# A change to a kernel

A Trainium2 kernel in raw Bass. Each change is traced through the code before it is run; then its result is given, and at the end why.

## The inputs

The reference program's inputs, by name, type and shape:

~~~text
x: float32 [1, 512, 512]
ctx_1024: float32 [1, 8192, 512]
itok_BxS_0_4095: int32 [1, 512]
itok_BxS2_1_4095: int32 [1, 8192]
L0_xattn_W_q: float32 [512, 512]
L0_xattn_b_q: float32 [512]
L0_xattn_W_kv: float32 [512, 1024]
L0_xattn_b_kv: float32 [1024]
L0_xattn_W_o: float32 [512, 512]
L0_xattn_b_o: float32 [512]
L0_attn_w_qkv: float32 [512, 1536]
L0_attn_w_o: float32 [512, 512]
L0_attn_log_scale: float32 [16]
L0_ffn_router_w: float32 [32, 512]
L0_ffn_router_bias: float32 [32]
L0_ffn_gate_w: float32 [32, 128, 512]
L0_ffn_up_w: float32 [32, 128, 512]
L0_ffn_down_w: float32 [32, 512, 128]
L0_ffn_sgate_w: float32 [512, 512]
L0_ffn_sup_w: float32 [512, 512]
L0_ffn_sdown_w: float32 [512, 512]
~~~

## The kernel

This version passes the check below. Parts that the changes do not touch are left out, as marked.

~~~python
import math
from contextlib import ExitStack
import concourse.bass as bass
from concourse import mybir
F32 = mybir.dt.float32
F32R = mybir.dt.float32r
I32 = mybir.dt.int32
ALU = mybir.AluOpType
ACT = mybir.ActivationFunctionType
AX = mybir.AxisListType.X
T = 512
D = 512
NKEY = 8192
NCH = 16
NE = 36
SCALE = 1.0 / math.sqrt(32.0)
EPS = 1e-5
MAGIC = 12582912.0
INV2PI = 0.15915494309189535
P2A = 6.28125
P2B = 0.0019350051879882812
P2C = 3.019915981956753e-07
HALF_PI = 1.5707963267948966
NEG = -1.0e30
class Engine:
    def __init__(self, e, sem):
        self.e, self.sem, self.n, self.seen = e, sem, 0, {}
    def wait(self, *marks):
        for m in marks:
            if m is None:
                continue
            if isinstance(m, list):
                self.wait(*m)
                continue
            sem, value = m
            if self.seen.get(id(sem), 0) < value:
                self.e.wait_ge(sem, value)
                self.seen[id(sem)] = value
    def sig(self, ins):
        self.n += 1
        ins.then_inc(self.sem, 1)
        return (self.sem, self.n)
    def last(self):
        return (self.sem, self.n) if self.n else None
class Lane:
    def __init__(self, sem):
        self.sem, self.n = sem, 0
    def dma(self, q, out, in_):
        out, in_ = (a.bitcast(F32) if a.dtype == F32R else a for a in (out, in_))
        q.e.dma_start(out, in_).then_inc(self.sem, 16)
        self.n += 16
        return (self.sem, self.n)
def build(nc, A, out):
    top = ExitStack()
    with top:
        def sem(name):
            return top.enter_context(nc.semaphore(name))
        PE = Engine(nc.tensor, sem("pe_done"))
        DV = Engine(nc.vector, sem("dve_done"))
        AC = Engine(nc.scalar, sem("act_done"))
        PL = Engine(nc.gpsimd, sem("pool_done"))
        SP = Engine(nc.sync, sem("sp_done"))
        lanes = []
        def lane(name):
            lanes.append(Lane(sem(name)))
            return lanes[-1]
        def stack():
            st = ExitStack()
            def sb(name, shape, dt=F32):
                return st.enter_context(nc.sbuf_tensor(name, shape, dt))
            return st, sb
        def barrier(but=()):
            marks = [x.last() for x in (PE, DV, AC, PL)] + [(l.sem, l.n) for l in lanes if l.n and l not in but]
            for x in (PE, DV, AC, PL, SP):
                x.wait(marks)
        def split(src, hi, lo, ready, free=None, lo_engine=None):
            AC.wait(ready, free)
            m = AC.sig(nc.scalar.copy(hi, src))
            x = lo_engine or DV
            x.wait(ready, free, m)
            return x.sig(x.e.tensor_tensor(lo, src, hi.bitcast(F32), ALU.subtract))
        def mm3(o, lh, ll, rh, rl, nk, first=True, last=True, between=None):
            for k in range(nk):
                for i, (a_, b_) in enumerate(((lh, rh), (lh, rl), (ll, rh))):
                    ins = nc.tensor.matmul(o, a_(k), b_(k), start=first and k + i == 0,
                                           stop=last and k == nk - 1 and i == 2)
                    if between and k + i < nk + 1:
                        between()
            return ins
        kscr = nc.dram_tensor("kscr", (4, NCH, 2, 128, 512), F32, kind="Internal").ap()
        vscr = nc.dram_tensor("vscr", (4, NCH, 128, 512), F32, kind="Internal").ap()
        cscr = nc.dram_tensor("cscr", (8, 2, 2, 16, 2, 512), F32, kind="Internal").ap()
        qscr = nc.dram_tensor("qscr", (4, 128, 4, 512), F32, kind="Internal").ap()
        wscr = nc.dram_tensor("wscr", (NE, 512), F32, kind="Internal").ap()
        PS = top.enter_context(nc.psum_tensor("PS", [128, 8, 512], F32))
        base, sbp = stack()
        ident = sbp("ident", [128, 128])
        cst = sbp("cst", [128, 48])
        ones = sbp("ones", [128, 32])
        X = sbp("X", [128, 4, 512])
        st6 = sbp("st6", [128, 4, 6])
        mv = sbp("mv", [128, 4, 2])
        rstd = sbp("rstd", [128, 4])
        epst = sbp("epst", [128, 1])
        hpi = sbp("hpi", [128, 1])
        l_c = lane("l_const")
        l_a = lane("l_a")
        l_b = lane("l_b")
        l_w = lane("l_w")
        t_const = l_c.dma(SP, ident[:, :], A["c_ident"])
        t_const = l_c.dma(SP, cst[:, :], A["cst"])
        t_ones = DV.sig(nc.vector.memset(ones[:, :], 1.0))
        DV.sig(nc.vector.memset(hpi[:, :], HALF_PI))
        t_eps = DV.sig(nc.vector.memset(epst[:, :], EPS))
        def warm(n, bank):
            for i in range(n):
                nc.tensor.matmul(PS[:, bank, 0:128], ident[:, :], ident[:, :], start=True, stop=True)
        def normalize(src, xn, t, ready):
            DV.wait(ready)
            m = DV.sig(nc.vector.bn_stats(st6[:, t, :], src[:, t, :]))
            DV.wait(m)
            m = DV.sig(nc.vector.bn_aggr(mv[:, t, :], st6[:, t, :]))
            AC.wait(m, t_eps)
            m = AC.sig(nc.scalar.activation(rstd[:, t:t + 1], mv[:, t, 1:2], ACT.Sqrt, bias=epst[:, 0:1]))
            DV.wait(m)
            m = DV.sig(nc.vector.reciprocal(rstd[:, t:t + 1], rstd[:, t:t + 1]))
            DV.wait(m)
            return DV.sig(nc.vector.tensor_scalar(xn[:, t, :], src[:, t, :], mv[:, t, 0:1], rstd[:, t:t + 1],
                                                  ALU.subtract, ALU.mult))
        def transpose_tile(xn, hT, lT, t, ready):
            PE.wait(ready, t_const)
            for c in range(4):
                ins = nc.tensor.transpose(PS[:, 4 + t, c * 128:(c + 1) * 128], xn[:, t, c * 128:(c + 1) * 128], ident[:, :])
            cols = slice(t * 128, (t + 1) * 128)
            return split(PS[:, 4 + t, :].rearrange("p (c n) -> p c n", c=4), hT[:, :, cols], lT[:, :, cols], PE.sig(ins))
        def transpose_split(blk, hT, lT, ready, free=None):
            PE.wait(ready, t_const, free)
            tr = []
            for c in range(4):
                for t in range(4):
                    ins = nc.tensor.transpose(PS[:, c, t * 128:(t + 1) * 128], blk(t, c), ident[:, :])
                tr.append(PE.sig(ins))
            done = []
            for c in range(4):
                done.append(split(PS[:, c, :], hT[:, c, :], lT[:, c, :], tr[c], free))
            return done
        cross, sbc = stack()
        nm = sbc("nm", [128, 16, 4])
        R = [sbc(f"R{i}", [128, 4, 512], F32R) for i in range(4)]
        cs2 = sbc("cs2", [128, 2, 4, 512])
        two, sbt = stack()
        Wh = sbt("Wh", [128, 4, 1024], F32R)
        Wl = sbt("Wl", [128, 4, 1024], F32R)
        khd = [sbt(f"khd{i}", [128, 4, 768], F32R) for i in range(2)]
        kh = [x_[:, :, 0:512] for x_ in khd]
        kl = sbt("kl", [128, 4, 512], F32R)
        qe = sbt("qe", [128, 4, 512])
        s1, sb1 = stack()
        mpart = sb1("mpart", [128, 16, 4, NCH])
        qh = sb1("qh", [128, 4, 512], F32R)
        ql = sb1("ql", [128, 4, 512], F32R)
        rel = [sb1(f"rel{i}", [128, 2, 2, 256]) for i in range(2)]
        l_q = lane("l_q")
        def write_parts(q, ln, parts, first=0):
            for i, p_ in enumerate(parts):
                m_ = ln.dma(q, qscr[first + i], p_[:, :, :])
            return m_
        def Qs(p_, ix, cols=slice(0, 512)):
            x_ = (Wh, Wl)[ix // 8]
            o_ = ix % 8 * 512
            return x_[p_, o_ // 1024, o_ % 1024 + cols.start:o_ % 1024 + cols.stop]
        s1b, sbx = stack()
        y = [sbx(f"y{i}", [128, 4, 512]) for i in range(1)]
        yh, yl = R[0:2], R[2:4]
        kr = [sbx(f"kr{i}", [128, 4, 512]) for i in range(2)]
        ks, vo = cs2[:, 0, :, :], [cs2[:, 1, :, :]]
        cs = [sbx(f"cs{i}", [128, 2, 512]) for i in range(2)]
        ang = sbx("ang", [128, 1536])
        nn = sbx("nn", [128, 1536])
        cosv = sbx("cosv", [128, 1536])
        sinv = sbx("sinv", [128, 1536])
        wq, wk, wv, xn, qsw = ks, vo[0], kr[1], qe, kr[1]
# ... lines 183 to 188 left out
        def load_input(c):
            return l_y.dma(SP, y[0][:, :, :], A["y"][c].rearrange("p (k n) -> p k n", k=4))
# ... lines 191 to 198 left out
        t_wv = l_wv.dma(SP, wv[:, :, :], wkv_[:, :, 512:1024])
        PE.wait(t_const)
        warm(40, 7)
        DV.wait(tp, t_const)
        m = DV.sig(nc.vector.tensor_copy(ang[:, :], posi))
        DV.wait(m)
# ... lines 205 to 210 left out
        for part in (P2A, P2B, P2C):
# ... lines 212 to 221 left out
        t_sin = AC.sig(nc.scalar.activation(sinv[:, :], ang[:, :], ACT.Sin))
        AC.wait(m, t_eps)
        AC.sig(nc.scalar.activation(cosv[:, :], cosv[:, :], ACT.Sin, scale=-1.0, bias=hpi[:, 0:1]))
        AC.wait(t_sin)
        t_cs = AC.sig(nc.scalar.mul(nn[:, 0:1024], sinv[:, 0:1024], -1.0))
        SP.wait(t_cs)
# ... lines 228 to 231 left out
        t_cscr = [(l.sem, l.n) for l in l_t]
# ... lines 233 to 248 left out
        def query_input():
            PE.wait(t_n)
            for t in range(4):
                for c in range(4):
                    ins = nc.tensor.transpose(PS[:, t, c * 128:(c + 1) * 128], xn[:, t, c * 128:(c + 1) * 128], ident[:, :])
                cols = slice(t * 128, (t + 1) * 128)
                t_q.append(split(PS[:, t, :].rearrange("p (c n) -> p c n", c=4), xh[:, :, cols], xl[:, :, cols], PE.sig(ins)))
        def project_queries():
            PE.wait(t_q, t_wqs)
            for g in range(4):
                o = PS[:, (4, 5, 0, 1)[g], :]
                ins = mm3(o, lambda k: wqh[:, k, g * 128:(g + 1) * 128], lambda k: wql[:, k, g * 128:(g + 1) * 128],
                          lambda k: xh[:, k, :], lambda k: xl[:, k, :], 4)
                m_ = PE.sig(ins)
                AC.wait(m_)
                ev.append(AC.sig(nc.scalar.activation(qe[:, g, :], o, ACT.Identity, bias=cst[:, 8 + g:9 + g])))
                if g == 0:
                    ev_sign.append(AC.sig(nc.scalar.activation(sinq, sinv[:, 1024:1536], ACT.Copy, scale=cst[:, 20:21])))
            return m_
        ev_sign, qrot, qhm = [], {}, {}
        def rotate_query(g):
            z, x_ = qsw[:, g, :], qe[:, g, :]
            DV.wait(ev[g], ev_sign, t_wvs)
            m_ = DV.sig(nc.vector.stream_shuffle(z, x_, halves))
            DV.wait(m_)
            a = DV.sig(nc.vector.tensor_tensor(x_, x_, cosq, ALU.mult))
            b_ = DV.sig(nc.vector.tensor_tensor(z, z, sinq, ALU.mult))
            DV.wait(a, b_)
            qrot[g] = DV.sig(nc.vector.tensor_tensor(x_, x_, z, ALU.add))
        def query_high(g):
            AC.wait(qrot[g])
            qhm[g] = AC.sig(nc.scalar.copy(qh[:, g, :], qe[:, g, :]))
        def query_low():
            DV.wait(qhm[3], qrot[3])
            t_ql = DV.sig(nc.vector.tensor_tensor(ql[:, :, :], qe[:, :, :], qh[:, :, :].bitcast(F32), ALU.subtract))
            SP.wait(qhm[3], t_ql)
            qout.append(write_parts(SP, l_q, (qh, ql)))
        qout = []
        l_cs = [lane(f"l_cs{i}") for i in range(2)]
        l_ko = lane("l_ko")
        l_lo = lane("l_lo")
        l_vo = lane("l_vo")
        yin, yhm, ylm, csm = {}, {}, {}, {}
        k_use, kh_out, kl_out, v_out, khm, khd_m, kl_m = {}, {}, {}, {}, {}, {}, {}
        kev, ropes = {}, {}
        halves = [(i + 16) % 32 for i in range(32)]
        maxfree, cycle, half = [None] * 3, [0], {}
        bank = [0, [None, None]]
        slot, events = [0], {}
        def at_slot(n, fn, *a_):
            events.setdefault(n, []).append((fn, a_))
        def tick():
            for fn, a_ in events.pop(slot[0], []):
                fn(*a_)
            slot[0] += 1
        def load_y(c):
            if c < NCH:
                SP.wait(yhm.get(c - 1), ylm.get(c - 1))
                yin[c] = load_input(c)
        def load_cs(c):
            if c < NCH:
                SP.wait(ropes.get((c - 2, 3)))
                for r in range(0, 128, 32):
                    csm[c] = l_cs[c % 2].dma(SP, cs[c % 2][r:r + 32, :, :],
                                             cscr[c // 2, c % 2].rearrange("s f t n -> (s f) t n"))
        def y_high(c, k):
            AC.wait(yin[c], k_use.get(c - 2))
            yhm[c] = AC.sig(nc.scalar.copy(yh[c % 2][:, k, :], y[0][:, k, :]))
        def y_low(c):
            PL.wait(yin[c], k_use.get(c - 2), yhm[c])
            ylm[c] = PL.sig(nc.gpsimd.tensor_tensor(yl[c % 2][:, :, :], y[0][:, :, :], yh[c % 2][:, :, :].bitcast(F32),
                                                    ALU.subtract))
            load_y(c + 1)
        def rope(c, g):
            x, z, ct = kr[c % 2][:, g, :], ks[:, g, :], cs[c % 2]
            DV.wait(kev[c][g], t_wqs, ropes.get((c - 1, g)))
            m = DV.sig(nc.vector.stream_shuffle(z, x, halves))
            E = PL if c else DV
# ... lines 327 to 330 left out
            ropes[c, g] = E.sig(E.e.tensor_tensor(x, x, z, ALU.add))
            E.wait(ropes[c, g], max_last.get(c - 2))
            khd_m[c, g] = E.sig(E.e.tensor_tensor(khd[c % 2][:, g, 512:768], x[:, 0:256], x[:, 256:512], ALU.subtract))
            if g == 3:
                load_cs(c + 2)
        def key_high(c, g):
            x_ = khd[c % 2]
            AC.wait(ropes[c, g], max_last.get(c - 2), kh_out.get(c - 2))
            khm[c, g] = AC.sig(nc.scalar.copy(x_[:, g, 0:512], kr[c % 2][:, g, :]))
        def key_low(c):
            PL.wait(khm[c, 3], kl_out.get(c - 1), k_use[-1])
            kl_m[c] = PL.sig(nc.gpsimd.tensor_tensor(kl[:, :, :], kr[c % 2][:, :, :], kh[c % 2][:, :, :].bitcast(F32),
                                                     ALU.subtract))
            SP.wait(khm[c, 3])
            kh_out[c] = l_ko.dma(SP, kscr[:, c, 0].rearrange("g p n -> p g n"), kh[c % 2][:, :, :])
            SP.wait(kl_m[c])
            kl_out[c] = l_lo.dma(SP, kscr[:, c, 1].rearrange("g p n -> p g n"), kl[:, :, :])
        def score_pairs(c, g, qp, which, left, right):
            for t in range(2):
                qt = 2 * qp + t
                for hd in range(4):
                    rows = slice(32 * hd, 32 * hd + 32)
                    keys = slice(256, 512) if hd // 2 == which else slice(512, 768)
                    o = PS[:, 2 * (left if hd // 2 == which else right) + hd % 2, t * 256:(t + 1) * 256]
                    ins = nc.tensor.matmul(o, qh[rows, g, qt * 128:(qt + 1) * 128], khd[c % 2][rows, g, keys],
                                           start=True, stop=True)
            return PE.sig(ins)
        def relu(i, b, m):
            AC.wait(m)
            return AC.sig(nc.scalar.activation(rel[i][:, :, :, :],
                                               PS[:, 2 * b:2 * b + 2, :].rearrange("p j (t n) -> p j t n", t=2), ACT.Relu))
        def larger(c, g, qp, hp, i, b, *marks):
            DV.wait(*marks)
            for j in range(2):
                for t in range(2):
                    m = DV.sig(nc.vector.tensor_tensor_reduce(
                        out=rel[i][:, j, t, :], in0=PS[:, 2 * b + j, t * 256:(t + 1) * 256], in1=rel[i][:, j, t, :],
                        scale=1.0, scalar=NEG, op0=ALU.add, op1=ALU.max,
                        accum_out=mpart[:, 4 * (2 * hp + j) + g, 2 * qp + t, c:c + 1]))
            return m
        def maxima_1(c, i):
            g, qp = i // 2, i % 2
            r = [(cycle[0] + j) % 3 for j in range(3)]
            PE.wait(qhm[g], khm[c, g], khd_m[c, g], maxfree[r[0]], maxfree[r[1]])
            m = score_pairs(c, g, qp, 0, r[0], r[1])
            half[c, i] = r, relu(0, r[1], m)
        def maxima_2(c, i):
            g, qp = i // 2, i % 2
            r, t_r = half.pop((c, i))
            cycle[0] += 1
            PE.wait(maxfree[r[2]], t_r)
            max_last[c] = m = score_pairs(c, g, qp, 1, r[1], r[2])
            maxfree[r[2]] = t_l = relu(1, r[2], m)
            maxfree[r[1]] = larger(c, g, qp, 1, 0, r[1], m, t_r)
            maxfree[r[0]] = larger(c, g, qp, 0, 1, r[0], t_l)
        max_last = {}
        kp = [kh[0], kl, kh[1]]
        vt = [qe[:, i, :].rearrange("p (j n) -> p j n", j=4) for i in range(3)]
        l_qs = lane("l_qs")
        l_k = [lane(f"l_k{i}") for i in range(3)]
        l_v = [lane(f"l_v{i}") for i in range(3)]
        NB = 4 * NCH
        kin, vin, qk_use, pv_use = {}, {}, {}, {}
        def load_k(n):
            if n >= NB:
                return
            g, c = n // NCH, n % NCH
            i = n % 3
            SP.wait(pv_use.get(n - 3), qk_use.get(n - 3))
            for row, part in ((0, 0), (32, 0), (64, 1)):
                kin[n] = l_k[i].dma(SP, kp[i][row:row + 32, :, :], kscr[g, c, part].rearrange("(h p) n -> p h n", h=4))
            vin[n] = l_v[i].dma(SP, vt[i], vscr[g, c].rearrange("p (j n) -> p j n", j=4))
        yin[1], yhm[0], ylm[0] = t_y1, t_y0s, t_y0s
        SP.wait(t_cscr[0])
        load_cs(0)
        SP.wait(t_cscr[1])
        load_cs(1)
        PE.wait(t_wks)
        def at(u, m, fn, *a_):
            at_slot(12 * u + m, fn, *a_)
        for g, u in enumerate((4, 5, 7, 9)):
            at(u, 0, rope, 0, g)
            at(u, 1, rotate_query, g)
            at(u + 1, 4, key_high, 0, g)
            at(u + 1, 8, query_high, g)
        at(12, 0, query_low)
        for c in range(NCH):
            if c + 1 < NCH:
                d = 0 if c else 4
                for k, (u, m) in enumerate(((0, 9), (1, 4), (1, 9), (2, 4))):
                    at(8 * c + u + d, m, y_high, c + 1, k)
                at(8 * c + 2 + d, 4, y_low, c + 1)
            for g in range(4):
                if c:
                    at(8 * c + g + 1, 10, rope, c, g)
                    at(8 * c + g + 5, 4, key_high, c, g)
            at(8 * c + (8 if c else 11), 5, key_low, c)
            for i in range(8):
                n = 8 * c + i
                m = max(12 * (6 + n), 12 * 10 + 11 * n)
                at_slot(m + 2, maxima_1, c, i)
                at_slot(m + 7, maxima_2, c, i)
        for c in range(NCH):
            kev[c] = []
            for u in range(8):
                if c == 0 and u == 3:
                    query_input()
                if c == 0 and u == 4:
# ... lines 439 to 443 left out
                bank[0] += 1
                PE.wait(yhm[c], ylm[c], bank[1][b])
                H, L = yh[c % 2], yl[c % 2]
                if u < 4:
# ... lines 448 to 458 left out
                if u < 4:
                    AC.wait(kl_m.get(c - 2), list(qrot.values()) if c == 1 else None)
                    m = AC.sig(nc.scalar.activation(kr[c % 2][:, u, :], PS[:, 6 + b, :], ACT.Identity,
                                                    bias=cst[:, 12 + u:13 + u]))
                    kev[c].append(m)
                else:
                    AC.wait(v_out.get(c - 1))
                    m = AC.sig(nc.scalar.copy(vo[0][:, :, (u - 4) * 128:(u - 3) * 128],
                                              PS[:, 6 + b, :].rearrange("p (g n) -> p g n", g=4)))
                bank[1][b] = m
                tick()
            SP.wait(m)
            v_out[c] = l_vo.dma(SP, vscr[:, c].rearrange("g p n -> p g n"), vo[0][:, :, :])
        while events:
            tick()
        SP.wait(k_use[NCH - 1], qout, kh_out[NCH - 1], kl_out[NCH - 1], v_out[NCH - 1], max_last[NCH - 2])
        for i, w_ in enumerate((0, 1, 0)):
            for j, x_ in enumerate((Wh, Wl)):
                t_qst = l_qs.dma(SP, x_[32 * i:32 * i + 32, :, :].rearrange("p a b -> p (a b)")
                                 .rearrange("p (h m) -> p h m", h=2),
                                 qscr[w_].rearrange("(j h p) g n -> p j h (g n)", j=2, h=2)[:, j])
        load_k(0)
        load_k(1)
        PL.wait(max_last[NCH - 2], kh_out[NCH - 2], kl_out[NCH - 1])
        for i in range(2):
            PL.sig(nc.gpsimd.memset(kp[i][96:97, :, :].bitcast(F32), 1.0))
        DV.wait(DV.last())
        t_nm = DV.sig(nc.vector.tensor_reduce(nm[:, :, :], mpart[:, :, :, :], AX, ALU.max, negate=True))
        barrier([l_qs] + l_k + l_v)
        s1b.close()
        s1.close()
        s2, sb2 = stack()
        nmT = sb2("nmT", [16, 512], F32R)
        P = [sb2(f"P{i}", [128, 4, 512]) for i in range(4)]
        acc = [[sb2(f"acc{g}{i}", [128, 4, 512]) for i in range(2)] for g in range(2)]
        rec = sb2("rec", [128, 512])
        on = [sb2(f"on{i}", [128, 512]) for i in range(2)]
        pr2 = sb2("pr2", [128, 512])
        tm2 = sb2("tm2", [128, 512])
        n2 = sb2("n2", [128, 512])
        ex = sb2("ex", [128, 4])
        for qt in range(4):
            ins = nc.tensor.transpose(PS[0:16, 0, qt * 128:(qt + 1) * 128], nm[:, :, qt], ident[:, :])
        m = PE.sig(ins)
        warm(18, 1)
        AC.wait(m)
        t_nmT = AC.sig(nc.scalar.copy(nmT[:, :], PS[0:16, 0, :]))
        t_k1 = PL.sig(nc.gpsimd.memset(kp[2][96:97, :, :].bitcast(F32), 1.0))
        SP.wait(t_nmT)
        for j, x_ in enumerate((Wh, Wl)):
            t_qmx = l_q.dma(SP, x_[96:97, :, :], nmT[8 * j:8 * j + 8, :])
        t_pos = l_a.dma(SP, n2[:, :], A["c_pos"].to_broadcast([128, 512]))
        t_wo = l_w.dma(SP, acc[1][0][:, :, :], A["wo_x"].rearrange("(k p) n -> p k n", p=128))
        t_ex = AC.sig(nc.scalar.activation(ex[:, :], cst[:, 4:8], ACT.Exp))
        PL.wait(t_pos, t_ex, t_k1)
        def pool(ins):
            m_ = PL.sig(ins)
            PL.wait(m_)
            return m_
        pool(nc.gpsimd.tensor_scalar(pr2[:, :], n2[:, :], cst[:, 2:3], None, ALU.mult))
        for g in range(4):
            a = cs2[:, 1, g, :]
            pool(nc.gpsimd.tensor_scalar(a, pr2[:, :], ex[:, g:g + 1], None, ALU.mult))
            pool(nc.gpsimd.tensor_scalar(n2[:, :], a, INV2PI, MAGIC, ALU.mult, ALU.add))
            pool(nc.gpsimd.tensor_scalar(n2[:, :], n2[:, :], MAGIC, None, ALU.subtract))
            for part in (P2A, P2B, P2C):
                pool(nc.gpsimd.tensor_scalar(tm2[:, :], n2[:, :], part, None, ALU.mult))
                pool(nc.gpsimd.tensor_tensor(a, a, tm2[:, :], ALU.subtract))
            t_ang2 = pool(nc.gpsimd.tensor_scalar(a, a, 3.1415925, -3.1415925, ALU.min, ALU.max))
        spfree = [t_nmT, None, None]
        npair = 0
        Pfree, expm, accm = {}, {}, {}
        O, DEN = PS[:, 6, :], PS[:, 7, :]
        dfree = None
        total = NB * 4
        PE.wait(t_qst, t_qmx, t_k1, t_ones)
        accfree = [None, None]
        final = {}
        def on_pe(kt):
            return kt % 8 == 7
        def denominators(g):
            PE.wait(accm[64 * g + 62], accm[64 * g + 61])
            for i in range(2):
                for hd in range(4):
                    ins = nc.tensor.matmul(PS[32 * hd:32 * hd + 32, 7, :], ones[:, :], acc[g % 2][i][:, hd, :],
                                           start=False, stop=i == 1)
            accfree[g % 2] = final[g] = PE.sig(ins)
        def outputs(g):
            DV.wait(final[g])
            m_ = DV.sig(nc.vector.reciprocal(rec[:, :], DEN))
            DV.wait(m_, onm[g])
            free = m_
            o = on[g % 2]
            m_ = DV.sig(nc.vector.tensor_tensor(o[:, :], o[:, :], rec[:, :], ALU.mult))
            DV.wait(m_)
            m_ = DV.sig(nc.vector.tensor_scalar(o[:, :], o[:, :], cst[:, 16 + g:17 + g], None, ALU.add))
            DV.wait(m_)
            m_ = DV.sig(nc.vector.tensor_copy(R[0][:, g, :], o[:, :]))
            DV.wait(m_)
            return free, DV.sig(nc.vector.tensor_tensor(R[1][:, g, :], o[:, :], R[0][:, g, :].bitcast(F32), ALU.subtract))
        onm = {}
        def scores(p):
            s, pr = p // 2, p % 2
            n, j = s // 4, s % 4
            g = s // 64
            b = p % 3
            PE.wait(kin[n], spfree[b])
            for i in range(2):
                hd = 2 * pr + i
                ins = nc.tensor.matmul(PS[:, 2 * b + i, :], kp[n % 3][0:97, hd, j * 128:(j + 1) * 128],
                                       Qs(slice(0, 97), 4 * hd + g), start=True, stop=True)
            m = PE.sig(ins)
            if j == 3:
                qk_use[n] = m
            AC.wait(m, Pfree.get(s - 4), accm.get(s - 4))
            expm[s, pr] = spfree[b] = AC.sig(nc.scalar.activation(
                P[s % 4][:, 2 * pr:2 * pr + 2, :], PS[:, 2 * b:2 * b + 2, :], ACT.Exp, scale=SCALE))
        def add_up(s):
# ... lines 577 to 583 left out
            if nth < 2:
                DV.wait(accfree[g % 2], t_wos if g == 1 else None)
                accm[s] = DV.sig(nc.vector.tensor_copy(a[:, :, :], P[s % 4][:, :, :]))
            else:
                DV.wait(accm[before])
                accm[s] = DV.sig(nc.vector.tensor_tensor(a[:, :, :], a[:, :, :], P[s % 4][:, :, :], ALU.add))
        def values(z):
            n, j = z // 4, z % 4
            g, kt = z // 64, z % 64
            PE.wait(vin[n], expm[z, 0], expm[z, 1])
            if kt == 0:
                PE.wait(onm.get(g - 1))
            for hd in range(4):
                ins = nc.tensor.matmul(PS[32 * hd:32 * hd + 32, 6, :], vt[n % 3][:, j, 32 * hd:32 * hd + 32],
                                       P[z % 4][:, hd, :], start=kt == 0, stop=kt == 63)
            if kt == 63:
                m = PE.sig(ins)
                AC.wait(m)
                onm[g] = AC.sig(nc.scalar.copy(on[g % 2][:, :], O))
            if on_pe(kt):
                if kt == 7:
                    PE.wait(dfree)
                for hd in range(4):
                    ins = nc.tensor.matmul(PS[32 * hd:32 * hd + 32, 7, :], ones[:, :], P[z % 4][:, hd, :],
                                           start=kt == 7, stop=False)
            Pfree[z] = pv_use[n] = PE.sig(ins)
            if j == 3:
                load_k(n + 3)
        load_k(2)
        queue, turn = [], 0
# ... lines 614 to 641 left out
        W = [sbe(f"We{i}", [128, 1536]) for i in range(3)]
# ... lines 643 to 649 left out
        QK = [[sbq(f"QK{i}{w_}", [128, 4, 512], F32R) for w_ in "hl"] for i in range(2)]
        def project(extra, xn, hT, lT, between=None):
            if extra is not None:
                for qt in range(4):
                    m_ = DV.sig(nc.vector.tensor_tensor(X[:, qt, :], X[:, qt, :], extra, ALU.add))
                DV.wait(m_)
            norm, done = [], []
            for qt in range(6):
                if qt < 4:
                    PE_m = PE.sig(mm3(PS[:, qt, :], lambda k: R[0][:, k, qt * 128:(qt + 1) * 128],
                                      lambda k: R[1][:, k, qt * 128:(qt + 1) * 128],
                                      lambda k: R[2][:, k, :], lambda k: R[3][:, k, :], 4))
                    DV.wait(PE_m)
                    m_ = DV.sig(nc.vector.tensor_tensor(X[:, qt, :], X[:, qt, :], PS[:, qt, :], ALU.add))
                    norm.append(normalize(X, xn, qt, m_))
                if qt >= 4:
                    warm(6, 7)
                if qt >= 2:
                    done.append(transpose_tile(xn, hT, lT, qt - 2, norm[qt - 2]))
            return done, PE_m
# ... lines 670 to 688 left out
        l_w3 = [lane(f"l_w3{i}") for i in range(3)]
        t_w3 = [l_w3[p_].dma(SP, w3[p_][:, :, :], A["w_qkv"].rearrange("(k p) n -> p k n", p=128)[:, :, p_ * 512:(p_ + 1) * 512])
                for p_ in range(3)]
        AC.wait(t_ang2)
        m = AC.sig(nc.scalar.activation(cs2[:, 0, :, :], cs2[:, 1, :, :], ACT.Abs))
        AC.wait(m, t_eps)
        AC.sig(nc.scalar.activation(cs2[:, 1, :, :], cs2[:, 1, :, :], ACT.Sin))
        t_sin = AC.sig(nc.scalar.activation(cs2[:, 0, :, :], cs2[:, 0, :, :], ACT.Sin, scale=-1.0, bias=hpi[:, 0:1]))
        def split_w3(p_, free=None):
            return split(w3[p_][:, :, :], w3h[p_][:, :, :], w3l[p_][:, :, :], t_w3[p_], free, PL)
        t_ws = [split_w3(0)]
        t_xT, t_used = project(bo, xn2, R[0], R[1])
        t_ws += [split_w3(1), split_w3(2, t_used)]
        DV.wait(t_sin)
        t_cs2 = DV.sig(nc.vector.tensor_scalar(cs2[:, 1, :, :], cs2[:, 1, :, :], cst[:, 20:21], None, ALU.mult))
        for i in range(2):
            t_mxz = PL.sig(nc.gpsimd.memset(mxz[i][:, :, :], 0.0))
        AC.wait(t_const)
        AC.sig(nc.scalar.copy(idr[:, :], ident[:, :]))
        AC.sig(nc.scalar.activation(onr[:, :], ident[:, :], ACT.Identity, scale=0.0, bias=1.0))
        AC.wait(t_mask)
        t_mkr = AC.sig(nc.scalar.copy(mkr[:, :], mask))
        evs, hl2, rot, hi = {}, {}, {}, {}
        def rotate(part, g):
            x, y_ = qk[part][:, g, :], xsw[part][:, g, :]
            DV.wait(evs[part][g], t_cs2, t_xT)
            a_ = DV.sig(nc.vector.stream_shuffle(y_, x, halves))
            DV.wait(a_)
            a_ = DV.sig(nc.vector.tensor_tensor(x, x, cs2[:, 0, g, :], ALU.mult))
            b_ = DV.sig(nc.vector.tensor_tensor(y_, y_, cs2[:, 1, g, :], ALU.mult))
            DV.wait(a_, b_)
            rot[part, g] = DV.sig(nc.vector.tensor_tensor(x, x, y_, ALU.add))
        def parts(part, g):
            AC.wait(rot[part, g])
            hi[part, g] = AC.sig(nc.scalar.copy(QK[part][0][:, g, :], qk[part][:, g, :]))
        def low_part(part, g):
            DV.wait(hi[part, g], rot[part, g])
            hl2[part, g] = DV.sig(nc.vector.tensor_tensor(QK[part][1][:, g, :], qk[part][:, g, :],
                                                          QK[part][0][:, g, :].bitcast(F32), ALU.subtract))
# ... lines 728 to 730 left out
        turn = [0]
        def row_maxima(g, qt, hp, b):
            w = 128 * (qt + 1)
            PE.wait(hi[0, g], hi[1, g], pairfree[b], t_mkr)
            for hd in (2 * hp, 2 * hp + 1):
                nc.tensor.matmul(PS[:, 2 * b + hd % 2, 0:w], QK[0][0][rows[hd], g, qt * 128:(qt + 1) * 128],
                                 QK[1][0][rows[hd], g, 0:w], start=True, stop=False)
            for hd in (2 * hp, 2 * hp + 1):
                ins = nc.tensor.matmul(PS[:, 2 * b + hd % 2, w - 128:w], idr[:, :], mkr[:, 0:128], start=False, stop=True)
            DV.wait(PE.sig(ins), t_nmt.get(g - 2), t_mxz)
            pairfree[b] = mred[g] = DV.sig(nc.vector.tensor_reduce(
                mxz[g % 2][:, qt, 64 * hp:64 * hp + 64:32], PS[:, 2 * b:2 * b + 2, 0:w], AX, ALU.max, negate=True))
        early = [(g, qt, hp) for g in range(2) for qt in (3, 2, 1, 0) for hp in range(2)]
        def between_values():
            if slots[0] >= 18 and slots[0] % 3 == 2 and early:
                row_maxima(*early.pop(0), turn[0] % 2)
                turn[0] += 1
            slots[0] += 1
        slots = [0]
        for part in range(3):
            PE.wait(t_ws[part], t_xT)
            evs[part] = []
            for u in range(4):
                o = PS[:, (4 if part != 1 else 0) + u, :]
                if part == 2:
                    PE.wait(evs[0][u])
                    if u == 0:
                        pairfree[0], pairfree[1] = evs[1][1], evs[1][3]
# ... lines 759 to 796 left out
        def shifts(g):
            b = 2
            PE.wait(mred[g], pairfree[b])
            for qt in range(4):
                ins = nc.tensor.transpose(PS[:, 2 * b, qt * 128:(qt + 1) * 128], mxz[g % 2][:, qt, :], ident[:, :])
            t_nmt[g] = PE.sig(ins)
            AC.wait(t_nmt[g], st_use.get(g - 2))
            pairfree[b] = t_nmz[g] = AC.sig(nc.scalar.copy(nmz[g % 2][:, :], PS[:, 2 * b, :]))
# ... lines 805 to 827 left out
        def values(n):
            g, j = bursts[n]
            w = 512 - 128 * j
            PE.wait(ex2[n], oc_free.get(g - 1), pairfree[3])
            for hd in range(4):
                nc.tensor.matmul(PS[rows[hd], 6, 128 * j:512], V2[:, j, 128 * g + 32 * hd:128 * g + 32 * hd + 32],
                                 Pt[n % 3][:, hd, 0:w], start=j == 0, stop=j == 3)
            for hd in range(4):
                ins = nc.tensor.matmul(PS[rows[hd], 7, 128 * j:512], ones[:, :], Pt[n % 3][:, hd, 0:w],
                                       start=j == 0, stop=j == 3)
            pfree[n] = m = PE.sig(ins)
            if j == 3:
                AC.wait(m, t_at.get(g - 2))
                c_ = AC.sig(nc.scalar.copy(oc[g % 2][:, :], PS[:, 6, :]))
                DV.wait(m)
                r_ = DV.sig(nc.vector.reciprocal(rc[g % 2][:, :], PS[:, 7, :]))
                oc_free[g] = [c_, r_]
                DV.wait(c_, r_)
                m = DV.sig(nc.vector.tensor_tensor(oc[g % 2][:, :], oc[g % 2][:, :], rc[g % 2][:, :], ALU.mult))
                t_at[g] = split(oc[g % 2][:, :], R[0][:, g, :], R[1][:, g, :], m)
        for i, x_ in enumerate(early):
# ... lines 849 to 869 left out
        t_xT, _ = project(None, xn2, R[0], R[1])
# ... lines 871 to 892 left out
        def load_e(e):
            if e >= NE:
                return
            SP.wait(es.get(e - 3))
            win[e] = l_e[e % 3].dma(SP, W[e % 3][:, :], A["w_e"][e])
        def load_wb(e):
            if e >= NE:
                return
            SP.wait(hm.get(e - 3))
            wbin[e] = l_wb[e % 3].dma(SP, wb[e % 3][:, :], wscr[e:e + 1, :].to_broadcast([128, 512]))
        def split_e(e):
            if e < NE:
                es[e] = split(W[e % 3][:, :], Eh[e % 4][:, :], El[e % 4][:, :], win[e], dn.get(e - 4), PL)
# ... lines 906 to 954 left out
        def weights_out():
            PE.wait(t_rp)
            for t in range(4):
                ins = nc.tensor.transpose(PS[0:32, 0, t * 128:(t + 1) * 128], rp[:, t, :], ident[:, :])
            m = PE.sig(ins)
            AC.wait(m, t_wT0)
            m = AC.sig(nc.scalar.copy(wT[0:32, :], PS[0:32, 0, :]))
            SP.wait(m)
            t_ws = l_c.dma(SP, wscr, wT[:, :])
            return t_ws
        PE.wait(t_xT)
        def weigh(e):
            x = hf_[e % 2][:, :]
            DV.wait(um[e], wbin[e])
            m_ = DV.sig(nc.vector.tensor_tensor(x, x, wb[e % 3][:, :], ALU.mult))
            hm[e] = split(x, hh[e % 2][:, :], hl_[e % 2][:, :], m_, dn.get(e - 2))
        for e in range(NE + 2):
            if e < NE:
                if e >= 1:
                    split_e(e + 1)
                H, L = Eh[e % 4], El[e % 4]
# ... lines 976 to 988 left out
                G, U = PS[:, 4 + 2 * (e % 2), :], PS[:, 5 + 2 * (e % 2), :]
# ... lines 990 to 997 left out
            if e >= 2:
                z = e - 2
                PE.wait(hm[z])
                H, L = Eh[z % 4][:, 1024:1536], El[z % 4][:, 1024:1536]
# ... lines 1002 to 1012 left out
        SP.wait([(l.sem, l.n) for l in lanes if l.n])
# ... lines 1014 to 1017 left out
INV_FREQ = None
def kernel(**inputs):
# ... lines 1020 to 1023 left out
    I = {k: np.asarray(v) for k, v in inputs.items()}
# ... lines 1025 to 1046 left out
    cst = np.zeros((128, 48), f)
# ... lines 1048 to 1073 left out
    feed, A = {}, {}
    for name, a in ar.items():
        a = np.ascontiguousarray(a)
        feed["in_" + name] = a
        A[name] = nc.dram_tensor("in_" + name, a.shape, _mybir.dt.from_np(a.dtype), kind="ExternalInput").ap()
    out = nc.dram_tensor("out_0", (1, 512, 512), _mybir.dt.float32, kind="ExternalOutput").ap()
# ... lines 1080 to 1083 left out
~~~

## The check

Each version is built for the chip and then run in the instruction-level simulator with its race detector on. The run must end, and the outputs must be finite and agree with the reference within bounds. A version can fail by a data race, a semaphore race, a deadlock, NaN or inf, wrong values, a read of memory that it has not written, or a refusal by the build. The simulator fills memory that was never written with NaN and refuses most reads of bytes that still belong to an earlier tile.

## Change 1, to the kernel above

~~~diff
--- before.py
+++ after.py
@@ -103,6 +103,7 @@
         rstd = sbp("rstd", [128, 4])
         epst = sbp("epst", [128, 1])
         hpi = sbp("hpi", [128, 1])
+        ex = sbp("ex", [128, 4])
         l_c = lane("l_const")
         l_a = lane("l_a")
         l_b = lane("l_b")
@@ -112,6 +113,8 @@
         t_ones = DV.sig(nc.vector.memset(ones[:, :], 1.0))
         DV.sig(nc.vector.memset(hpi[:, :], HALF_PI))
         t_eps = DV.sig(nc.vector.memset(epst[:, :], EPS))
+        AC.wait(t_const)
+        t_ex = AC.sig(nc.scalar.activation(ex[:, :], cst[:, 4:8], ACT.Exp))
         def warm(n, bank):
             for i in range(n):
                 nc.tensor.matmul(PS[:, bank, 0:128], ident[:, :], ident[:, :], start=True, stop=True)
@@ -155,6 +158,7 @@
         kh = [x_[:, :, 0:512] for x_ in khd]
         kl = sbt("kl", [128, 4, 512], F32R)
         qe = sbt("qe", [128, 4, 512])
+        nmT = sbt("nmT", [128, 512], F32R)
         s1, sb1 = stack()
         mpart = sb1("mpart", [128, 16, 4, NCH])
         qh = sb1("qh", [128, 4, 512], F32R)
@@ -173,10 +177,9 @@
         y = [sbx(f"y{i}", [128, 4, 512]) for i in range(1)]
         yh, yl = R[0:2], R[2:4]
         kr = [sbx(f"kr{i}", [128, 4, 512]) for i in range(2)]
-        ks, vo = cs2[:, 0, :, :], [cs2[:, 1, :, :]]
+        ks, vo = sbx("ks", [128, 4, 512]), [sbx("vo", [128, 4, 512])]
         cs = [sbx(f"cs{i}", [128, 2, 512]) for i in range(2)]
-        ang = sbx("ang", [128, 1536])
-        nn = sbx("nn", [128, 1536])
+        ang, nn = [cs2[:, i, :, :].rearrange("p a b -> p (a b)")[:, 0:1536] for i in range(2)]
         cosv = sbx("cosv", [128, 1536])
         sinv = sbx("sinv", [128, 1536])
         wq, wk, wv, xn, qsw = ks, vo[0], kr[1], qe, kr[1]
@@ -285,7 +288,7 @@
             qout.append(write_parts(SP, l_q, (qh, ql)))
         qout = []
         l_cs = [lane(f"l_cs{i}") for i in range(2)]
-        l_ko = lane("l_ko")
+        l_ko = [lane(f"l_ko{i}") for i in range(2)]
         l_lo = lane("l_lo")
         l_vo = lane("l_vo")
         yin, yhm, ylm, csm = {}, {}, {}, {}
@@ -342,7 +345,7 @@
             kl_m[c] = PL.sig(nc.gpsimd.tensor_tensor(kl[:, :, :], kr[c % 2][:, :, :], kh[c % 2][:, :, :].bitcast(F32),
                                                      ALU.subtract))
             SP.wait(khm[c, 3])
-            kh_out[c] = l_ko.dma(SP, kscr[:, c, 0].rearrange("g p n -> p g n"), kh[c % 2][:, :, :])
+            kh_out[c] = l_ko[c % 2].dma(SP, kscr[:, c, 0].rearrange("g p n -> p g n"), kh[c % 2][:, :, :])
             SP.wait(kl_m[c])
             kl_out[c] = l_lo.dma(SP, kscr[:, c, 1].rearrange("g p n -> p g n"), kl[:, :, :])
         def score_pairs(c, g, qp, which, left, right):
@@ -383,13 +386,70 @@
             maxfree[r[2]] = t_l = relu(1, r[2], m)
             maxfree[r[1]] = larger(c, g, qp, 1, 0, r[1], m, t_r)
             maxfree[r[0]] = larger(c, g, qp, 0, 1, r[0], t_l)
+        angle_steps, trig, wave = [], [None] * 4, {}
+        def load_positions():
+            SP.wait(t_cscr, list(qrot.values()))
+            wave["pos"] = l_a.dma(SP, cosv[:, 0:512], A["c_pos"].to_broadcast([128, 512]))
+        def first_angle():
+            DV.wait(wave["pos"], t_ex)
+            wave["pr"] = DV.sig(nc.vector.tensor_scalar(cosv[:, 512:1024], cosv[:, 0:512], cst[:, 2:3], None, ALU.mult))
+        def angle_step(g, k):
+            a, n_ = cs2[:, 1, g, :], cs2[:, 0, g, :]
+            DV.wait(trig[g] if k else wave["pr"])
+            if k == 0:
+                ins = nc.vector.tensor_scalar(a, cosv[:, 512:1024], ex[:, g:g + 1], None, ALU.mult)
+            elif k == 1:
+                ins = nc.vector.tensor_scalar(n_, a, INV2PI, MAGIC, ALU.mult, ALU.add)
+            elif k == 2:
+                ins = nc.vector.tensor_scalar(n_, n_, MAGIC, None, ALU.subtract)
+            elif k < 6:
+                ins = nc.vector.scalar_tensor_tensor(a, n_, -(P2A, P2B, P2C)[k - 3], a, ALU.mult, ALU.add)
+            else:
+                ins = nc.vector.tensor_scalar(a, a, 3.1415925, -3.1415925, ALU.min, ALU.max)
+            trig[g] = DV.sig(ins)
+        def wave_step(g, k):
+            a, n_ = cs2[:, 1, g, :], cs2[:, 0, g, :]
+            AC.wait(wave[g, k - 1] if k else trig[g])
+            if k == 0:
+                ins = nc.scalar.activation(n_, a, ACT.Abs)
+            elif k == 1:
+                ins = nc.scalar.activation(a, a, ACT.Sin, scale=cst[:, 20:21])
+            else:
+                ins = nc.scalar.activation(n_, n_, ACT.Sin, scale=-1.0, bias=hpi[:, 0:1])
+            wave[g, k] = AC.sig(ins)
         max_last = {}
         kp = [kh[0], kl, kh[1]]
         vt = [qe[:, i, :].rearrange("p (j n) -> p j n", j=4) for i in range(3)]
-        l_qs = lane("l_qs")
+        l_qs = [lane(f"l_qs{i}") for i in range(2)]
         l_k = [lane(f"l_k{i}") for i in range(3)]
         l_v = [lane(f"l_v{i}") for i in range(3)]
         NB = 4 * NCH
+        l_nm = [lane(f"l_nm{g}") for g in range(4)]
+        t_qst, t_nmg, t_qmx, nm_free = {}, {}, {}, {}
+        def hot(n):
+            for _ in range(n):
+                nc.tensor.matmul(PS[:, 7, :], qh[:, 0, 0:128], qh[:, 0, :], start=True, stop=True)
+        def load_queries():
+            SP.wait(k_use[NCH - 1], k_use[NCH - 2], qout)
+            for i, w_ in enumerate((0, 1, 0)):
+                for j, x_ in enumerate((Wh, Wl)):
+                    t_qst[j] = l_qs[j].dma(SP, x_[32 * i:32 * i + 32, :, :].rearrange("p a b -> p (a b)")
+                                           .rearrange("p (h m) -> p h m", h=2),
+                                           qscr[w_].rearrange("(j h p) g n -> p j h (g n)", j=2, h=2)[:, j])
+        def maxima_out(g):
+            DV.wait(DV.last())
+            t_nmg[g] = DV.sig(nc.vector.tensor_reduce(nm[:, g:16:4, :], mpart[:, g:16:4, :, :], AX, ALU.max, negate=True))
+        def maxima_rows(g):
+            PE.wait(t_nmg[g], bank[1][0], nm_free.get(g - 1))
+            for qt in range(4):
+                ins = nc.tensor.transpose(PS[0:4, 6, qt * 128:(qt + 1) * 128], nm[:, g:16:4, qt], ident[:, :])
+            AC.wait(PE.sig(ins))
+            nm_free[g] = m = AC.sig(nc.scalar.copy(nmT[32 * g:32 * g + 4, :], PS[0:4, 6, :]))
+            SP.wait(m, k_use[NCH - 1], k_use[NCH - 2])
+            for j, x_ in enumerate((Wh, Wl)):
+                t_qmx[g] = l_nm[g].dma(SP, x_[96:97, :, :].rearrange("p a b -> p (a b)")
+                                       .rearrange("p (h g n) -> p h g n", h=2, g=4)[:, :, g, :],
+                                       nmT[32 * g + 2 * j:32 * g + 2 * j + 2, :])
         kin, vin, qk_use, pv_use = {}, {}, {}, {}
         def load_k(n):
             if n >= NB:
@@ -408,31 +468,45 @@
         PE.wait(t_wks)
         def at(u, m, fn, *a_):
             at_slot(12 * u + m, fn, *a_)
+        def first_key(c):
+            return 8 * c - (4 if c == NCH - 1 else 0)
         for g, u in enumerate((4, 5, 7, 9)):
             at(u, 0, rope, 0, g)
             at(u, 1, rotate_query, g)
             at(u + 1, 4, key_high, 0, g)
             at(u + 1, 8, query_high, g)
         at(12, 0, query_low)
+        at(26, 0, load_positions)
+        at(28, 0, first_angle)
+        for g in range(4):
+            for k in range(7):
+                at(29 + 7 * g + k, 0, angle_step, g, k)
+            for k in range(3):
+                at(64 + 3 * g + k, 11, wave_step, g, k)
         for c in range(NCH):
             if c + 1 < NCH:
                 d = 0 if c else 4
                 for k, (u, m) in enumerate(((0, 9), (1, 4), (1, 9), (2, 4))):
-                    at(8 * c + u + d, m, y_high, c + 1, k)
-                at(8 * c + 2 + d, 4, y_low, c + 1)
+                    at(8 * c + u + d, m - (7 if c == 14 else 0), y_high, c + 1, k)
+                at(8 * c + 2 + d, 4 - (7 if c == 14 else 0), y_low, c + 1)
             for g in range(4):
                 if c:
-                    at(8 * c + g + 1, 10, rope, c, g)
-                    at(8 * c + g + 5, 4, key_high, c, g)
-            at(8 * c + (8 if c else 11), 5, key_low, c)
+                    at(first_key(c) + g + 1, 10, rope, c, g)
+                    at(first_key(c) + g + 5, 4, key_high, c, g)
+            at(first_key(c) + (8 if c else 11), 5, key_low, c)
             for i in range(8):
                 n = 8 * c + i
-                m = max(12 * (6 + n), 12 * 10 + 11 * n)
+                m = max(12 * (6 + n), 12 * 10 + 11 * n) - 2 * max(0, n - 8 * 14)
                 at_slot(m + 2, maxima_1, c, i)
                 at_slot(m + 7, maxima_2, c, i)
-        for c in range(NCH):
-            kev[c] = []
-            for u in range(8):
+                if c == NCH - 1 and i % 2:
+                    at_slot(m + 9, maxima_out, i // 2)
+                    at_slot(m + 17, maxima_rows, i // 2)
+        order = [(c, u) for c in range(NCH - 2) for u in range(8)]
+        order += [(NCH - 2 + v % 2, 4 * h + u) for h in range(2) for v in range(2) for u in range(4)]
+        for c, u in order:
+            kev.setdefault(c, [])
+            if True:
                 if c == 0 and u == 3:
                     query_input()
                 if c == 0 and u == 4:
@@ -467,71 +541,35 @@
                                               PS[:, 6 + b, :].rearrange("p (g n) -> p g n", g=4)))
                 bank[1][b] = m
                 tick()
-            SP.wait(m)
-            v_out[c] = l_vo.dma(SP, vscr[:, c].rearrange("g p n -> p g n"), vo[0][:, :, :])
+            if u == 7:
+                SP.wait(m)
+                v_out[c] = l_vo.dma(SP, vscr[:, c].rearrange("g p n -> p g n"), vo[0][:, :, :])
+                if c == NCH - 1:
+                    load_queries()
+        PE.wait(bank[1][1])
         while events:
             tick()
-        SP.wait(k_use[NCH - 1], qout, kh_out[NCH - 1], kl_out[NCH - 1], v_out[NCH - 1], max_last[NCH - 2])
-        for i, w_ in enumerate((0, 1, 0)):
-            for j, x_ in enumerate((Wh, Wl)):
-                t_qst = l_qs.dma(SP, x_[32 * i:32 * i + 32, :, :].rearrange("p a b -> p (a b)")
-                                 .rearrange("p (h m) -> p h m", h=2),
-                                 qscr[w_].rearrange("(j h p) g n -> p j h (g n)", j=2, h=2)[:, j])
+            if slot[0] % 3 == 0:
+                hot(1)
         load_k(0)
         load_k(1)
-        PL.wait(max_last[NCH - 2], kh_out[NCH - 2], kl_out[NCH - 1])
-        for i in range(2):
-            PL.sig(nc.gpsimd.memset(kp[i][96:97, :, :].bitcast(F32), 1.0))
-        DV.wait(DV.last())
-        t_nm = DV.sig(nc.vector.tensor_reduce(nm[:, :, :], mpart[:, :, :, :], AX, ALU.max, negate=True))
-        barrier([l_qs] + l_k + l_v)
+        barrier(l_qs + l_k + l_v + l_nm)
         s1b.close()
         s1.close()
         s2, sb2 = stack()
-        nmT = sb2("nmT", [16, 512], F32R)
         P = [sb2(f"P{i}", [128, 4, 512]) for i in range(4)]
         acc = [[sb2(f"acc{g}{i}", [128, 4, 512]) for i in range(2)] for g in range(2)]
         rec = sb2("rec", [128, 512])
         on = [sb2(f"on{i}", [128, 512]) for i in range(2)]
-        pr2 = sb2("pr2", [128, 512])
-        tm2 = sb2("tm2", [128, 512])
-        n2 = sb2("n2", [128, 512])
-        ex = sb2("ex", [128, 4])
-        for qt in range(4):
-            ins = nc.tensor.transpose(PS[0:16, 0, qt * 128:(qt + 1) * 128], nm[:, :, qt], ident[:, :])
-        m = PE.sig(ins)
-        warm(18, 1)
-        AC.wait(m)
-        t_nmT = AC.sig(nc.scalar.copy(nmT[:, :], PS[0:16, 0, :]))
-        t_k1 = PL.sig(nc.gpsimd.memset(kp[2][96:97, :, :].bitcast(F32), 1.0))
-        SP.wait(t_nmT)
-        for j, x_ in enumerate((Wh, Wl)):
-            t_qmx = l_q.dma(SP, x_[96:97, :, :], nmT[8 * j:8 * j + 8, :])
-        t_pos = l_a.dma(SP, n2[:, :], A["c_pos"].to_broadcast([128, 512]))
+        t_k1 = [PL.sig(nc.gpsimd.memset(kp[i][96:97, :, :].bitcast(F32), 1.0)) for i in range(3)]
         t_wo = l_w.dma(SP, acc[1][0][:, :, :], A["wo_x"].rearrange("(k p) n -> p k n", p=128))
-        t_ex = AC.sig(nc.scalar.activation(ex[:, :], cst[:, 4:8], ACT.Exp))
-        PL.wait(t_pos, t_ex, t_k1)
-        def pool(ins):
-            m_ = PL.sig(ins)
-            PL.wait(m_)
-            return m_
-        pool(nc.gpsimd.tensor_scalar(pr2[:, :], n2[:, :], cst[:, 2:3], None, ALU.mult))
-        for g in range(4):
-            a = cs2[:, 1, g, :]
-            pool(nc.gpsimd.tensor_scalar(a, pr2[:, :], ex[:, g:g + 1], None, ALU.mult))
-            pool(nc.gpsimd.tensor_scalar(n2[:, :], a, INV2PI, MAGIC, ALU.mult, ALU.add))
-            pool(nc.gpsimd.tensor_scalar(n2[:, :], n2[:, :], MAGIC, None, ALU.subtract))
-            for part in (P2A, P2B, P2C):
-                pool(nc.gpsimd.tensor_scalar(tm2[:, :], n2[:, :], part, None, ALU.mult))
-                pool(nc.gpsimd.tensor_tensor(a, a, tm2[:, :], ALU.subtract))
-            t_ang2 = pool(nc.gpsimd.tensor_scalar(a, a, 3.1415925, -3.1415925, ALU.min, ALU.max))
-        spfree = [t_nmT, None, None]
+        spfree = [None, None, None]
         npair = 0
         Pfree, expm, accm = {}, {}, {}
         O, DEN = PS[:, 6, :], PS[:, 7, :]
         dfree = None
         total = NB * 4
-        PE.wait(t_qst, t_qmx, t_k1, t_ones)
+        PE.wait(list(t_qst.values()), t_k1, t_ones)
         accfree = [None, None]
         final = {}
         def on_pe(kt):
@@ -562,7 +600,7 @@
             n, j = s // 4, s % 4
             g = s // 64
             b = p % 3
-            PE.wait(kin[n], spfree[b])
+            PE.wait(kin[n], spfree[b], t_qmx[g])
             for i in range(2):
                 hd = 2 * pr + i
                 ins = nc.tensor.matmul(PS[:, 2 * b + i, :], kp[n % 3][0:97, hd, j * 128:(j + 1) * 128],
@@ -689,18 +727,11 @@
         l_w3 = [lane(f"l_w3{i}") for i in range(3)]
         t_w3 = [l_w3[p_].dma(SP, w3[p_][:, :, :], A["w_qkv"].rearrange("(k p) n -> p k n", p=128)[:, :, p_ * 512:(p_ + 1) * 512])
                 for p_ in range(3)]
-        AC.wait(t_ang2)
-        m = AC.sig(nc.scalar.activation(cs2[:, 0, :, :], cs2[:, 1, :, :], ACT.Abs))
-        AC.wait(m, t_eps)
-        AC.sig(nc.scalar.activation(cs2[:, 1, :, :], cs2[:, 1, :, :], ACT.Sin))
-        t_sin = AC.sig(nc.scalar.activation(cs2[:, 0, :, :], cs2[:, 0, :, :], ACT.Sin, scale=-1.0, bias=hpi[:, 0:1]))
         def split_w3(p_, free=None):
             return split(w3[p_][:, :, :], w3h[p_][:, :, :], w3l[p_][:, :, :], t_w3[p_], free, PL)
         t_ws = [split_w3(0)]
         t_xT, t_used = project(bo, xn2, R[0], R[1])
         t_ws += [split_w3(1), split_w3(2, t_used)]
-        DV.wait(t_sin)
-        t_cs2 = DV.sig(nc.vector.tensor_scalar(cs2[:, 1, :, :], cs2[:, 1, :, :], cst[:, 20:21], None, ALU.mult))
         for i in range(2):
             t_mxz = PL.sig(nc.gpsimd.memset(mxz[i][:, :, :], 0.0))
         AC.wait(t_const)
@@ -711,7 +742,7 @@
         evs, hl2, rot, hi = {}, {}, {}, {}
         def rotate(part, g):
             x, y_ = qk[part][:, g, :], xsw[part][:, g, :]
-            DV.wait(evs[part][g], t_cs2, t_xT)
+            DV.wait(evs[part][g], t_xT, wave[g, 1], wave[g, 2])
             a_ = DV.sig(nc.vector.stream_shuffle(y_, x, halves))
             DV.wait(a_)
             a_ = DV.sig(nc.vector.tensor_tensor(x, x, cs2[:, 0, g, :], ALU.mult))
~~~

### Trace

1. Hunks in order.
- `ex` moves to the base stack; its Exp runs early on ACT.
- `nmT` becomes [128,512] in stack `two`.
- `ks`, `vo` get their own tiles; `ang`, `nn` become views of `cs2`.
- `l_ko` becomes two lanes, by `c % 2`.
- New `load_positions`, `first_angle`, `angle_step` (DVE), `wave_step` (ACT) on `cosv`, `cs2`.
- New `l_qs[0..1]`, `l_nm[0..3]`, `hot` (bank 7), `load_queries` (`Wh`, `Wl` rows 0:96), `maxima_out`, `maxima_rows` (bank 6, `nmT`, row 96).
- Slots shift for chunks 14 and 15; the unit order becomes keys 14, keys 15, values 14, values 15.
- The tail loses `SP.wait(k_use[15], qout, kh_out[15], kl_out[15], v_out[15], max_last[14])` and the `PL.wait`; the `kp` memsets move behind the barrier.
- `scores` waits `t_qmx[g]`; `rotate` waits `wave[g,1]`, `wave[g,2]`.

2. `ex`. `AC.wait(t_const)` covers `cst`; the reader chain starts with `DV.wait(wave["pos"], t_ex)`. Closed by that wait. Space: s1b trades `ang`, `nn` (12 KiB) for `ks`, `vo` (16 KiB), `nmT` adds 2 KiB; the total cannot be formed from the printed lines.

3. `ang`, `nn` in `cs2`, `cosv` overwritten. Earlier readers include the `cscr` DMAs (partly left out) and the query rotation. `load_positions` waits `t_cscr` and all `qrot`; every `angle_step` follows through `wave["pos"]`, `wave["pr"]`. Inside a chain `DV.wait(trig[g])` orders each step. `angle_step(3,6)` is at unit 56, before `wave_step(0,0)` at unit 64, so `trig[g]` is the final mark. `wave_step` k=1 rewrites `a` after `wave[g,0]` has read it. Sin with scale `cst[:,20:21]` replaces the later multiply; equal only for a ±1 column, which the left-out `cst` lines decide. A pointer scale is legal on ACT.

4. Slot order. The tick count per unit lies partly in left-out lines; `at` implies 12. Units: keys 14 at 112–115, keys 15 at 116–119, values 14 at 120–123, values 15 at 124–127. `y_low(15)`: unit 114, m=-3, slot 1365, before unit 116 (1392), so `ylm[15]` exists. `first_key(15)=116`: `rope(15,g)` at 12·(117+g)+10, after `kev[15][g]` at the end of unit 116+g. `max_last[13]`: n=111, m=max(1404,1341)=1404, `maxima_2` at 1411, before `rope(15,0)` at 1414, so it is final. `key_high(15,g)` at 1456..1492, `key_low(15)` at 12·124+5=1493. `key_low(14)` at 1445. No missing key arises.

5. Maxima spacing. For n>112, m=12(6+n)−2(n−112): spacing 10, so m+7 precedes the next m+2 (m+12). `maxima_1(15,0)`: n=120, m=1496, after `khm[15,0]`. Last: n=127, m=1566. `maxima_out` g=0..3 at 1515, 1535, 1555, 1575; `maxima_rows` at 1523, 1543, 1563, 1583.

6. `vo[0]` for values 15. Unit 124 evacuation waits `v_out.get(14)`, set at the end of unit 123. Closed.

7. `maxima_rows(0)` at slot 1523 = unit 126, offset 11. Does the transpose into bank 6 meet a value group? Whether offset 11 is the closing `tick()` after `bank[1][b] = m`, and which b unit 126 has, sits in left-out lines. At the closing tick `bank[1][0]` is the latest bank-6 evacuation and the transpose is ordered. Bank 6 is then reused only if unit 127 has b=0; with alternation from 0 it has b=1. Later rows wait `nm_free[g-1]`. Not decidable further.

8. `hot` writes bank 7 after `PE.wait(bank[1][1])`; `qh` is already waited through `qhm`. The barrier covers PE before `s1.close()`. `maxima_out`: `DV.wait(DV.last())` covers the `larger` accumulators. `nmT[32g:32g+4]` starts on a quadrant. Row 96 layout: `Qs` index 4·hd+g gives tensor hd//2, column ((hd%2)·4+g)·512, matching `(h g n)`; source rows 32g+2j+h are heads 2j+h. Values agree.

9. `load_queries` waits `k_use[15]`, `k_use[14]`, `qout`, where `k_use` is set in left-out lines; `load_k` no longer has its guard, so its accesses are listed next.

10. `load_k(0)`: `SP.wait(pv_use.get(-3), qk_use.get(-3))` is `None, None`. It writes `kp[0]=kh[0]` rows 0:96, reads `kscr[0,0]`, `vscr[0,0]`. Readers of `khd[0]`: the chunk-14 score matmuls, the Pool subtract in `key_low(14)` (SP waits `kl_m[14]`) and the DMA `kh_out[14]`. Matmuls: SP waits in `maxima_rows(3)` on the ACT copy, which waited on a PE mark later than `max_last[14]`. Ordered.

11. The DMA `kh_out[14]` on `l_ko[0]` reads `kh[0]`. Who waits for it? `key_high(c)` waits `kh_out.get(c-2)`; c=16 does not exist. In the passing code the single lane made `kh_out[15]` (value 256) cover it, and both the removed `SP.wait` and `PL.wait` held it. Now `l_ko[0]` reaches 128 with chunk 14, and the highest wait on it before the barrier is `kh_out[12]` (112) in `key_high(14,g)`. Write to `kh[0]` against that read is unordered.

12. `load_k(1)` writes `kp[1]=kl` rows 0:96. The DMA `kl_out[15]`, issued at slot 1493, reads `kl[:, :, :]`. `key_low` waits only `kl_out.get(c-1)`; `kl_out[15]` was waited only in the removed lines. SP waits after it: the evacuations before `v_out[15]`, `k_use`, `qout`, the `nm_free` copies; none depends on `l_lo` reaching 256. The `barrier` takes `l_lo` and `l_ko`, but it comes after both loads are issued. The Trainium skill, DMA: Bandwidth & Descriptors, states that two DMAs from one queue are not ordered and nothing orders them across the 16 engines; only the completion semaphore does. The race on `kl` stands on the printed lines.

13. Remaining. `kscr[0,0]`, `vscr[0,0]` writes reach SP through the `kh_out`, `kl_out`, `v_out` chains on ACT and Pool and the later SP waits. `vt` in `qe` was last used by the query phase, behind `qout`. The memsets on row 96 follow the barrier, disjoint from the loads' rows 0:96, and PE waits `t_k1`. `load_k(2)` comes after the barrier. `l_nm[g]` and `l_qs[j]` are waited at their full counts (32, 48).

14. Weighing. No build refusal or deadlock shows, though space is not summed. The loads `load_k(0)` and `load_k(1)` overwrite `kh[0]` and `kl` with no wait on the stores `kh_out[14]` and `kl_out[15]` that read them; the missing order holds on every schedule. The bank-6 case of step 7 is only possible. The forecast is a data race at the tail loads.

Verdict before the run: it fails with a data race (chance of passing: 10 in 100).

### Result

The version failed with a data race.

~~~text
RaceCondition: Single-core race (core 0)
WRITE(kl) without proper synchronization with prior op READ(kl) that updates l_lo to 256, but this WRITE only waited on l_lo >= 240. Both are SDMA packets (numbered per (queue, engine) ring, over the whole run, in the order their producers registered them): prior is packets on HWDGE queue of SP (qSPDynamicHW) engines 0,1,2,3,4,5,6,7,8,9,10,11,12,13,14,15 (#143 on engine 0); current is packets on HWDGE queue of SP (qSPDynamicHW) engines 0,1,2,3,4,5,6,7,8,9,10,11,12,13,14,15 (#163 on engine 0): the two DMAs spray these bytes over their engines differently (or the simulator does not know which en [cut]
Prior Instruction I-7647 :  SP DMACopy wait:S[pool_done]>=271 out=[dt.float32@kscr_set+2031616:[[512, 128], [2097152, 4], [1, 512]]] in=[dt.float32@kl_set:[[2048, 128], [512, 4], [1, 512]]] queue=qSPDynamicHW mode=Copy oob_is_err=True cce_op=AluOpType.bypass single_packet=False ant_dge_precooked=True  update:S[l_lo]+=16
Current Instruction I-8059 :  SP DMACopy out=[dt.float32@kl_set:[[2048, 32], [512, 4], [1, 512]]] in=[dt.float32@kscr_set+131072:[[512, 32], [16384, 4], [1, 512]]] queue=qSPDynamicHW mode=Copy oob_is_err=True cce_op=AluOpType.bypass single_packet=False ant_dge_precooked=True  update:S[l_k1]+=16
~~~

## Trying a fix

Step 12 found this fault: prior I-7647 is `kl_out[15]`, raising `l_lo` to 256; current I-8059 is the first DMA of `load_k(1)`, ordered only behind `l_lo` >= 240, which is `kl_out[14]`. The repair supplies the missing wait on SP; step 11's store gets one too.

~~~diff
--- before.py
+++ after.py
@@ -552,4 +552,5 @@
             if slot[0] % 3 == 0:
                 hot(1)
+        SP.wait(kh_out[NCH - 2], kl_out[NCH - 1])
         load_k(0)
         load_k(1)
~~~

SP now issues both tail loads only after `l_ko[0]` at 128 and `l_lo` at 256, the full counts of the stores reading `kh[0]` and `kl`. Both stores are issued earlier on SP and need nothing from the loads, so no deadlock arises, and no space changes. What remains is a fault hidden behind the barrier: a left-out use of `cs2`, or the sign scale moved into Sin. Neither shows in the printed lines, so a pass is more likely. Chance of passing: 85 in 100.

The patched version passed the check.

The run confirms the cure for this check; the patched version was not run on a chip. The `kl_out[NCH - 1]` wait cures the race. The `kh_out[NCH - 2]` wait adds an order that SP already had through `l_lo` at 240. With both waits before `load_k(0)`, its overlap with `kl_out[15]`, whose buffer it does not touch, is given up. The `kl_out` wait could stand between the two loads.

## Why change 1 failed

The rule comes from the Trainium skill, DMA: Bandwidth & Descriptors: nothing orders DMAs across the engines, only the full completion count does. Inside one ring a later write does follow an earlier read, but here the store covers 128 partitions and each key load only 32, so the read and the overwrite of a row can fall on different engines. In the kernel before the change, the tail `SP.wait(..., kl_out[NCH - 1], ...)` protected these loads. A chip could be harmed too: chunk 15's low keys could reach `kscr` overwritten, depending on timing (not run).

The trace in hindsight. The forecast was right. Step 12 decided it. Step 5 recounts correctly: the first arm of `max` is the larger for every n>112 (1584 against 1506 at n=126), so the spacing is 10 and m = 1496, 1566 and the listed slots hold. Steps 4, 7 and 9 rested on left-out lines (12 ticks a unit, the bank index, `k_use`), step 3 on the `cst` column. The run shows that the build accepts the space. The patched version leaves `maxima_rows` and `wave_step` unchanged, which settles the bank-6 and sign doubts for the check only.

Step 8 is false in "The barrier covers PE before `s1.close()`". The tick of slot 1583 leaves `slot[0]` at 1584, a multiple of 3, so one more `hot(1)` reads `qh` after the last PE mark, and `PE.last()` does not count it. Later PE marks do come after it, because matmuls complete in program order, and the patched version, which keeps this matmul, passed.

Step 11 is false in "Write to `kh[0]` against that read is unordered", and step 14 repeats it. `key_low(14)` issues `kl_out[14]` behind `kh_out[14]` on SP's queue, both over the same 128 partitions, and each engine's semaphore increment lands only after that engine's earlier writes. SP's known `l_lo >= 240` therefore covers `kh_out[14]`, and the failing run reports no race at `load_k(0)`, which is issued before `load_k(1)`.

To carry over. When a tail wait is deleted and DMAs now reload buffers before the barrier, list each buffer's last outgoing store and check that the issuing engine is ordered behind that store's full lane count, or behind another mark that comes only after the store has finished, as `l_lo` at 240 does for `kh_out[14]`; a shared queue does not order the two DMAs when they spread the bytes differently over the engines.
